# A change to a kernel

A Trainium2 kernel in raw Bass. Each change is traced through the code before it is run; then its result is given, and at the end why.

## The inputs

From the reference program:

~~~python
kernel_name = 'mk_conv_seq_d2_conv_nhwc256_r4_d6868b'
~~~

The reference program's inputs, by name, type and shape:

~~~text
x: float32 [1, 64, 64, 64]
L0_conv_sin_i: float32 [1, 64, 16]
L0_conv_cos_i: float32 [1, 64, 16]
L0_conv_sin_j: float32 [1, 64, 16]
L0_conv_cos_j: float32 [1, 64, 16]
L0_conv_gia: float32 [64]
L0_conv_bia: float32 [64]
L0_conv_gib: float32 [64]
L0_conv_bib: float32 [64]
L0_conv_Wq_i: float32 [64, 64]
L0_conv_Wkv_i: float32 [64, 128]
L0_conv_Wo_i: float32 [64, 64]
L0_conv_bo_i: float32 [64]
L0_conv_gja: float32 [64]
L0_conv_bja: float32 [64]
L0_conv_gjb: float32 [64]
L0_conv_bjb: float32 [64]
L0_conv_Wq_j: float32 [64, 64]
L0_conv_Wkv_j: float32 [64, 128]
L0_conv_Wo_j: float32 [64, 64]
L0_conv_bo_j: float32 [64]
L1_conv_ln1_w: float32 [64]
L1_conv_ln1_b: float32 [64]
L1_conv_in_proj_w: float32 [328, 64]
L1_conv_conv_w: float32 [192, 4]
L1_conv_conv_b: float32 [192]
L1_conv_dt_bias: float32 [8]
L1_conv_A_log: float32 [8]
L1_conv_D_param: float32 [8]
L1_conv_ssm_norm_w: float32 [128]
L1_conv_out_proj_w: float32 [64, 128]
L1_conv_ff_g: float32 [64]
L1_conv_ff_v: float32 [64, 64]
L1_conv_ff_b: float32 [64]
L1_conv_ln2_w: float32 [64]
L1_conv_ln2_b: float32 [64]
L1_conv_fc1_g: float32 [64]
L1_conv_fc1_v: float32 [64, 64]
L1_conv_fc1_b: float32 [64]
L1_conv_fc2_g: float32 [64]
L1_conv_fc2_v: float32 [64, 64]
L1_conv_fc2_b: float32 [64]
~~~

## The kernel

This version passes the check below. Parts that the changes do not touch are left out, as marked.

~~~python
from contextlib import ExitStack
import numpy as np
import concourse.bass as bass
from concourse import mybir
F32 = mybir.dt.float32
ALU = mybir.AluOpType
ACT = mybir.ActivationFunctionType
AX = mybir.AxisListType.X
P = 128
GRID = 64
DIM = 64
HEADS, HD = 4, 16
SSM_H, SSM_P, STATE = 8, 16, 32
INNER = SSM_H * SSM_P
LN_EPS = 1e-5
TILES = GRID // 2
CT = 8
CHUNKS = TILES // CT
CW = CT * GRID
ATT_CHUNKS = 2 * CHUNKS
PAIRS = ATT_CHUNKS * CT // 2
ATT_STEPS = 40
CONSTS = dict(ident=P, swap_sign=1, head_mask=HEADS, v_mask=P, tri=GRID, tri_quarter=GRID,
              later=P, ident2=GRID, mean_bd=P, sp_mask=2)
PARAMS = dict(wqkv_j=3 * DIM, wqkv_i=3 * DIM, cos_j=GRID, sin_j=GRID, cos_i=GRID,
              sin_i=GRID, wo_j=P, wo_i=P, w_xbc=INNER + 2 * STATE, tap_a=INNER + 2 * STATE, tap_b=INNER + 2 * STATE,
              w_dt=SSM_H, w_z=2 * P, w_out=2 * P, norm_w=2 * P, ff_vt=DIM, fc1_vt=P, fc2_vt=P,
              ff_v=DIM, fc1_v=DIM, fc2_v=DIM, conv_bx=INNER, dt_bias=SSM_H, a_log=SSM_H, d_par=SSM_H)
COLS = dict(ga_j=1, ba_j=1, gb_j=1, bb_j=1, ga_i=1, ba_i=1, gb_i=1, bb_i=1, bo_j=1, bo_i=1, ln1_w=1,
            ln1_b=1, ln2_w=1, ln2_b=1, ff_g=1, ff_b=1, fc1_g=1, fc1_b=1, fc2_g=1, fc2_b=1, conv_bbc=1)
def offsets(widths):
    at, out = 0, {}
    for name, w in widths.items():
        out[name] = (at, at + w)
        at += w
    return out, at
FOLD_STEP = 6
XT_STEP = (26, 29, 32, 35)
UT_STEP = (29, 32, 35, 38)
XP_STEP = (31, 31, 33, 33, 36, 36, 37, 37)
def attention_uses():
    steps = {-1: [("k", 0), ("q", 0), ("v", 0), ("vt0", 0), ("vt1", 0)]}
    for n in range(PAIRS):
        g, slot = divmod(n, 4)
        uses = []
        if g + 1 < ATT_CHUNKS:
            uses += [(k, g + 1) for k in (("k", "q"), ("v",), ("vt0",), ("vt1",))[slot]]
        if slot == 2 and 2 <= g < 2 + CHUNKS:
            uses.append(("yt", g - 2))
        if slot == 3 and g >= 1:
            uses.append(("wo", g - 1))
        if n == FOLD_STEP:
            uses.append(("fold", 0))
        steps[n] = uses
    for n in range(PAIRS, ATT_STEPS):
        steps[n] = []
    for n in range(ATT_STEPS):
        steps[n] += [("ut", q) for q in range(CHUNKS) if UT_STEP[q] == n]
        steps[n] += [("xt", q) for q in range(CHUNKS) if XT_STEP[q] == n]
        steps[n] += [("xp", k) for k, at in enumerate(XP_STEP) if at == n]
    steps[PAIRS + 2].append(("wo", ATT_CHUNKS - 1))
    return steps
GROUPS = ((0, 8), (8, 16), (16, 24), (24, 28), (28, 32))
SQUARE_STEP = (20, 22, 27, 31, 33)
PROJ_STEP = (22, 24, 29, 32, 34)
NORM_STEP = (25, 27, 32, 35, 37)
MLP_STEPS = ((28, 29, 30), (28, 30, 31), (37, 38, 39), (37, 38, 39), (38, 39, 40))
TAIL_STEP = 33
SSM_STEPS = 41
LAPS = 3
SOFTPLUS_STEP = 8
DT_STEP = 37
DT_PARTS = ((0, 2 * len(XP_STEP)), (2 * len(XP_STEP), TILES))
def ssm_uses():
    before = [("bc", 0), ("z0", 0), ("z1", 0)]
    steps = {m: [] for m in range(SSM_STEPS)}
    for m in range(TILES // 2 - len(XP_STEP)):
        steps[m].append(("xp", len(XP_STEP) + m))
    for c in range(1, CHUNKS):
        steps[CT * (c - 1)].append(("bc", c))
        steps[CT * (c - 1) + 4].append(("z0", c))
        steps[CT * (c - 1) + 5].append(("z1", c))
    for o in range(len(GROUPS)):
        steps[PROJ_STEP[o]] += [("ms", o), ("op", o)]
        steps[PROJ_STEP[o] + 1].append(("yo", o))
    for o in range(len(GROUPS)):
        for kind, at in zip(("f1", "f2", "fo"), MLP_STEPS[o]):
            steps[at].append((kind, o))
        steps[NORM_STEP[o]].append(("ht", o))
    return before, steps
def build(nc, x, consts, params, cols, out):
    co, n_consts = offsets(CONSTS)
# ... lines 93 to 102 left out
    turned = nc.dram_tensor("attention_j_turned", (GRID, GRID, DIM), F32, kind="Internal").ap()
    turned_w = turned.rearrange("i (u t j) c -> t i u (j c)", t=2, j=2)
    turned_r = turned.rearrange("(u t i) j c -> t i j u c", t=2, i=2)
    with ExitStack() as ctx:
        def sb(name, shape, where=ctx):
            return where.enter_context(nc.sbuf_tensor(name, shape, F32))
        def sem(name):
            return ctx.enter_context(nc.semaphore(name))
        bank = [ctx.enter_context(nc.psum_tensor(f"bank{b}", [P, CW], F32)) for b in range(8)]
        RING, SCORE, PT, OZ = bank[0:2], bank[2:4], bank[4:6], bank[6:8]
        DEC, YT = (bank[2], bank[3], bank[7]), bank[4:6]
        GB = (bank[6][:, 0:4 * GRID], bank[6][:, 4 * GRID:8 * GRID])
        def bank_of(r):
            tail = (RING[tail_at % 2], RING[(tail_at + 1) % 2]) + DEC
            return RING[r % 2] if r < tail_at else tail[(r - tail_at) % len(tail)]
        c_sb = sb("c_sb", [P, n_consts])
        p_sb = sb("p_sb", [P, n_params])
        l_sb = sb("l_sb", [P, n_cols])
        def cst(name):
            return c_sb[:, co[name][0]:co[name][1]]
        def par(name):
            return p_sb[:, po[name][0]:po[name][1]]
        def col(name, a=0, b=P):
            return l_sb[a:b, lo[name][0]:lo[name][1]]
# ... lines 127 to 157 left out
        q_bd = sb("q_bd", [P, 2, CT, 2, GRID], att)
        k_bd = sb("k_bd", [P, 2, HEADS, CW], att)
        v_bd = sb("v_bd", [P, 2, CT, P], att)
        s_max = sb("s_max", [P, 2, 8], att)
# ... lines 162 to 169 left out
        rot_cos = sb("rot_cos", [P, 2, CW], att)
        rot_sin = sb("rot_sin", [P, 2, CW], att)
        rot_swap = sb("rot_swap", [P, 2, CW], att)
        k_rot = sb("k_rot", [P, CW], att)
        v_dup = sb("v_dup", [P, CT, 2, GRID], att)
# ... lines 175 to 226 left out
        xn_ready = sem("xn_ready")
        ln_sum = sem("ln_sum")
        ln_negmean = sem("ln_negmean")
        ln_centred = sem("ln_centred")
        ln_squared = sem("ln_squared")
        ln_var = sem("ln_var")
        ln_log = sem("ln_log")
        ln_rstd = sem("ln_rstd")
        ln_done = sem("ln_done")
        ln_turned = sem("ln_turned")
        ring_filled = sem("ring_filled")
        rotated = sem("rotated")
        swapped = sem("swapped")
        q_ready = sem("q_ready")
        k_added = sem("k_added")
        k_ready = sem("k_ready")
        v_duped = sem("v_duped")
        v_ready = sem("v_ready")
        scored = sem("scored")
        s_maxed = sem("s_maxed")
        s_centred = sem("s_centred")
        exped = sem("exped")
        p_turned = sem("p_turned")
        p_copied = sem("p_copied")
        av_done = sem("av_done")
# ... lines 252 to 304 left out
        def filled(eng, use):
            r = ring_at[use]
            eng.wait_ge(ring_filled, r + 1)
            return bank_of(r)
        def drained(eng, use):
            kind, g = use
            signal, count = {
                "v": (v_duped, g + 1), "k": (rotated, 4 * g + 2), "q": (rotated, 4 * g + 4), "vt0": (v_ready, 2 * g + 1),
                "vt1": (v_ready, 2 * g + 2), "wo": (wo_biased, g + 1), "yt": (y_turned, g + 1),
                "xt": (x1_ready, g + 1), "ut": (u2_ready, g + 1), "bc": (bc_biased, g + 1),
                "z0": (z_ready, 2 * g + 1), "z1": (z_ready, 2 * g + 2), "xp": (dtv_ready, g + 1),
                "ms": (rms_logged, g + 1), "op": (y_normed, g + 1), "yo": (z1_ready, g + 1),
                "ht": (h_ready, g + 1), "f1": (f1_ready, g + 1), "f2": (f2_ready, g + 1),
                "fo": (o_added, g + 1), "fold": (w_out_ready, 1)}[kind]
            eng.wait_ge(signal, count)
        def ln_tiles(m):
            if m >= 2 * CHUNKS:
                return GROUPS[m - 2 * CHUNKS]
            return CT * (m % CHUNKS), CT * (m % CHUNKS) + CT
        def x_tiles(first, end):
            return x_tok[:, first // 2:end // 2, :].rearrange("p u n -> p (u n)")
        def in_chunk(o):
            return slice(GRID * (GROUPS[o][0] % CT), GRID * (GROUPS[o][0] % CT + GROUPS[o][1] - GROUPS[o][0]))
        def side(o):
            return min(o, 1) if o != 2 else 0
        def tiled(ap):
            return ap.rearrange("p (t j) -> p t j", j=GRID)
        def x_of(layer, q):
            return x_tok[:, 4 * q:4 * q + 4, :].rearrange("p u n -> p (u n)")
        def groups(ap):
            return ap.rearrange("p (a c) -> p a c", c=DIM)
        def xn_cols(d, c, sp):
            if d == 0:
                flat = xn_t[:, :, :, :].rearrange("p t s (k r) -> p (t s) k r", r=2)
                return flat[:, :, CT * c:CT * c + CT, sp].rearrange("p i k -> p k i")
            return xn_t[:, CT * c:CT * c + CT, sp, :]
        def wide(ap, n=CT):
            return ap.unsqueeze(1).broadcast_to([ap.shape[0], n, ap.shape[1]])
        def deep(ap, n):
            return ap.unsqueeze(2).broadcast_to([ap.shape[0], ap.shape[1], n])
        HALVES = [(tau, ip) for tau in range(2) for ip in range(2)]
        def part_of(tile, q, tau, ip):
            return tile[64 * tau:64 * tau + 64, 4 * q:4 * q + 4, DIM * ip:DIM * ip + DIM]
        def store(eng, o, tau):
            first, end = GROUPS[o]
            for ip in range(2):
                eng.dma_start(out_v[tau, ip, :, first // 2:end // 2],
                              x_tok[64 * tau:64 * tau + 64, first // 2:end // 2, DIM * ip:DIM * ip + DIM]).then_inc(out_done, 16)
        @block.sync
        def _(sp):
            for q in range(CHUNKS):
                for tau, ip in HALVES:
                    sp.dma_start(part_of(x_tok, q, tau, ip), x_v[tau, ip, :, 4 * q:4 * q + 4]).then_inc(x_in[q], 16)
                if q == 1:
                    sp.dma_start(c_sb[:, :], consts).then_inc(consts_in, 16)
            sp.dma_start(l_sb[:, :], cols).then_inc(cols_in, 16)
            late = po["w_xbc"][0]
            sp.dma_start(p_sb[:, :late], params[:, :late]).then_inc(params_in, 16)
            sp.dma_start(p_sb[:, late:], params[:, late:]).then_inc(late_in, 16)
            def swap(g):
                sp.wait_ge(rotated, 4 * g + 4)
                if g >= 1:
                    sp.wait_ge(k_added, g)
                    sp.wait_ge(q_ready, 2 * g)
                for odd in range(2):
                    sp.dma_start(rot_swap[odd:P:2, :, :], rot_sin[1 - odd:P:2, :, :]).then_inc(swapped, 16)
            for g in range(CHUNKS - 1):
                swap(g)
            for g in range(CHUNKS):
                swap(CHUNKS - 1 + g)
                sp.wait_ge(y_turned, g + 1)
                for tau in range(2):
                    sp.dma_start(turned_w[tau, :, 4 * g:4 * g + 4],
                                 y_tok[64 * tau:64 * tau + 64, g, :].rearrange("p (u n) -> p u n", u=4)).then_inc(turned_out, 16)
            sp.wait_ge(turned_out, 32 * CHUNKS)
            for q in range(CHUNKS):
                if q == 1:
                    swap(ATT_CHUNKS - 1)
                for tau, ip in HALVES:
                    sp.dma_start(part_of(back, q, tau, ip), turned_r[tau, ip, :, 4 * q:4 * q + 4]).then_inc(back_in[q], 16)
            sp.wait_ge(u_starts, 3)
            for q in range(CHUNKS):
                sp.wait_ge(u2_ready, q + 1)
                for dst, half, shift in ((ut_a, 1, 1), (ut_b, 0, 2), (ut_b, 1, 3)):
                    for m in range(2):
                        src = u2[64 * m:64 * m + 64, q, :].rearrange("p (t j) -> p t j", j=GRID)
                        sp.dma_start(dst[64 * half:64 * half + 64, CT * q:CT * q + CT, m, shift:GRID],
                                     src[:, :, 0:GRID - shift]).then_inc(ut_in[q], 16)
            for o in range(len(GROUPS)):
                sp.wait_ge(o_added, o + 1)
                store(sp, o, 0)
                if o < CHUNKS - 2:
                    store(sp, o, 1)
            sp.wait_ge(out_done, 64 * len(GROUPS))
        @block.tensor
        def _(pe):
            def mm(dst, lhsT, rhs, start=True, stop=True):
                return pe.matmul(dst, lhsT, rhs, start=start, stop=stop, skip_group_check=True)
            pe.wait_ge(consts_in, 16)
            def turn(dst, src, n=4):
                for k in range(n):
                    last = pe.transpose(dst[:, P * k:P * k + P], src[:, P * k:P * k + P], cst("ident"))
                return last
# ... lines 408 to 415 left out
            def take(use):
                r = ring_at[use]
                tail = 2 + len(DEC)
                if r >= tail_at + tail:
                    drained(pe, order[r - tail])
                elif r >= tail_at + 2:
                    pe.wait_ge(dec_exped, TILES)
                elif r >= 2:
                    drained(pe, order[r - 2])
                return bank_of(r)
            def att_use(use):
                kind, g = use
                if kind in ("xt", "ut", "xp"):
                    ssm_use(use)
                    return
                dst = take(use)
                d, c = divmod(g, CHUNKS)
                if kind in ("q", "k", "v"):
                    at = DIM * ("q", "k", "v").index(kind)
                    for m in range(2):
                        last = mm(dst[64 * m:64 * m + 64, :], w_att[d][:, at:at + DIM], xn_cols(d, c, m))
                elif kind in ("vt0", "vt1"):
                    if kind == "vt0":
                        pe.wait_ge(v_duped, g + 1)
                    half = int(kind[2])
                    last = turn(dst, v_dup[:, 4 * half:4 * half + 4, :, :].rearrange("p t r j -> p (t r j)"))
                elif kind == "wo":
                    pe.wait_ge(o_ready, 4 * g + 4)
                    last = mm(dst[:, :], par("wo_j" if d == 0 else "wo_i"),
                              o_t[:, g % 2, :, :].rearrange("p t j -> p (t j)"))
                elif kind == "yt":
                    pe.wait_ge(y_ready, g + 1)
                    last = turn(dst, y_t[:, 0, g, :])
                elif kind == "fold":
                    pe.wait_ge(out_scaled, 1)
                    for hh in range(2):
                        last = mm(dst[:, DIM * hh:DIM * hh + DIM], w_ops[:, P * hh:P * hh + P], par("ff_vt"))
                last.then_inc(ring_filled, 1)
            def ssm_use(use):
# ... lines 455 to 484 left out
                elif kind == "ms":
                    w = in_chunk(c)
                    if c < CHUNKS - 1:
                        pe.wait_ge(squares_added, c + 1)
                    else:
                        pe.wait_ge(y_squared, c + 1)
                    for hh in range(1 if c < CHUNKS - 1 else 2):
                        last = mm(dst[:, 0:w.stop - w.start], cst("mean_bd"), y_sq[:, hh, w], start=hh == 0,
                                  stop=c < CHUNKS - 1 or hh == 1)
                elif kind == "op":
                    w = in_chunk(c)
# ... lines 496 to 522 left out
            for n in range(ATT_STEPS):
                if n < PAIRS:
                    g, slot = divmod(n, 4)
                    if slot == 0:
                        pe.wait_ge(q_ready, 2 * g + 2)
                        pe.wait_ge(k_ready, 4 * g + 4)
                    if n >= 2:
# ... lines 530 to 571 left out
            for m in range(SSM_STEPS):
# ... lines 573 to 579 left out
                if 0 <= e < TILES:
# ... lines 581 to 588 left out
                    for hh in range(2):
                        at = P * (e % 4) + GRID * hh
                        for term in range(2):
                            for h4 in range(4):
                                h = 4 * hh + h4
                                xs = (dtx, x_bd)[term][:, k % 2, e % 4, h, :, :].rearrange("p s n -> p (s n)")
                                rhs = d_ident[:, h, :] if term else mix[:, e % LAPS, h, :]
                                last = mm(YT[k % 2][32 * h4:32 * h4 + 32, at:at + GRID], xs, rhs,
                                          start=term == 0, stop=term == 1)
                    last.then_inc(y_summed, 1)
                if m < TILES and m % 4 == 0:
                    k, c = m // 4, m // CT
                    if m % CT == 0:
# ... lines 602 to 614 left out
        def wait_ln_turned(eng, m):
            if m < CHUNKS:
                eng.wait_ge(ln_turned, m + 1)
            elif m < 2 * CHUNKS:
                filled(eng, ("ut", m - CHUNKS))
            else:
                filled(eng, ("ht", m - 2 * CHUNKS))
        def ln_shape(m):
            n = ln_tiles(m)[1] - ln_tiles(m)[0]
            return n, GRID * n
        def ln_vector_a(v, m):
            src = x_tiles(*ln_tiles(m))
            n, w = ln_shape(m)
            v.tensor_reduce(ln_s[:, m, 0:n], groups(src), AX, ALU.add).then_inc(ln_sum, 1)
            v.wait_ge(ln_sum, m + 1)
            v.tensor_scalar(ln_n[:, m, 0:n], ln_s[:, m, 0:n], -1.0 / DIM, None, ALU.mult).then_inc(ln_negmean, 1)
            v.wait_ge(ln_negmean, m + 1)
            v.tensor_tensor(groups(cen[:, m % 2, 0:w]), groups(src), deep(ln_n[:, m, 0:n], DIM), ALU.add).then_inc(ln_centred, 1)
        def ln_scalar_a(a, m):
            n, w = ln_shape(m)
            a.wait_ge(ln_centred, m + 1)
            if m >= 2:
                a.wait_ge(ln_var, m - 1)
            a.activation(sqr[:, m % 2, 0:w], cen[:, m % 2, 0:w], ACT.Square).then_inc(ln_squared, 1)
        def ln_vector_b(v, m):
            n, w = ln_shape(m)
            v.wait_ge(ln_squared, m + 1)
            v.tensor_reduce(ln_v[:, m, 0:n], groups(sqr[:, m % 2, 0:w]), AX, ALU.add).then_inc(ln_var, 1)
        def ln_scalar_b(a, m):
            n, w = ln_shape(m)
            a.wait_ge(ln_var, m + 1)
            a.activation(ln_l[:, m, 0:n], ln_v[:, m, 0:n], ACT.Ln, bias=eps_col[:, 0:1], scale=1.0 / DIM).then_inc(ln_log, 1)
            a.wait_ge(ln_log, m + 1)
            a.activation(ln_r[:, m, 0:n], ln_l[:, m, 0:n], ACT.Exp, scale=-0.5).then_inc(ln_rstd, 1)
        def ln_vector_c(v, m):
            n, w = ln_shape(m)
            v.wait_ge(ln_rstd, m + 1)
            if m >= 2:
                wait_ln_turned(v, m - 2)
            v.tensor_tensor(groups(xhat[:, m % 2, 0:w]), groups(cen[:, m % 2, 0:w]), deep(ln_r[:, m, 0:n], DIM), ALU.mult)\
                .then_inc(ln_done, 1)
        @block.vector
        def _(v):
# ... lines 658 to 673 left out
            def late_weights():
                v.wait_ge(late_in, 16)
                v.wait_ge(cols_in, 16)
                v.tensor_tensor(w_ops[:, :], par("w_out"), par("norm_w"), ALU.mult).then_inc(out_scaled, 1)
                for k, n in enumerate(("ff", "fc1", "fc2")):
                    v.tensor_tensor(nrm_q[:, k, :], par(f"{n}_v"), par(f"{n}_v"), ALU.mult).then_inc(nrm_sq, 1)
                v.wait_ge(nrm_sq, 3)
                v.tensor_reduce(nrm_s[:, :], nrm_q[:, :, :], AX, ALU.add).then_inc(nrm_sum, 1)
                v.tensor_scalar(d_half[:, :], par("d_par"), 0.5, None, ALU.mult).then_inc(d_ready, 1)
                v.tensor_tensor(w_xdt[:, 0:INNER], par("w_xbc")[:, 0:INNER], par("tap_a")[:, 0:INNER], ALU.mult).then_inc(taps_ready, 1)
                v.tensor_copy(w_xdt[:, INNER:INNER + SSM_H], par("w_dt")).then_inc(taps_ready, 1)
                v.tensor_tensor(w_xb[:, :], par("w_xbc")[:, 0:INNER], par("tap_b")[:, 0:INNER], ALU.mult).then_inc(taps_ready, 1)
                v.tensor_tensor(w_bca[:, :], par("w_xbc")[:, INNER:], par("tap_a")[:, INNER:], ALU.mult).then_inc(taps_ready, 1)
                v.tensor_tensor(w_bcb[:, :], par("w_xbc")[:, INNER:], par("tap_b")[:, INNER:], ALU.mult).then_inc(taps_ready, 1)
            def late_scales():
                v.wait_ge(nrm_rs, 1)
                for k, n in enumerate(("ff", "fc1", "fc2")):
                    v.tensor_tensor(nrm_g[:, k:k + 1], nrm_r[:, k:k + 1], col(f"{n}_g"), ALU.mult).then_inc(nrm_ready, 1)
                v.wait_ge(a_exped, 1)
                v.tensor_scalar(a_neg[:, :], a_exp[:, :], -1.0, None, ALU.mult).then_inc(a_ready, 1)
                v.wait_ge(d_ready, 1)
                v.tensor_tensor(d_ident[:, :, :], wide(cst("ident2"), SSM_H), deep(d_half[:, :], GRID), ALU.mult)\
                    .then_inc(d_ident_ready, 1)
            def dt_slices(part):
                cols_of = slice(SSM_H * DT_PARTS[part][0], SSM_H * DT_PARTS[part][1])
                return [dt_tmp[:, k, cols_of] for k in range(5)], [dt_fin[:, k, cols_of] for k in range(2)]
            def softplus_a(part):
                T, F = dt_slices(part)
                v.wait_ge(dtv_ready, DT_PARTS[part][1] // 2)
                v.scalar_tensor_tensor(T[1], T[0], -1.0, T[0], ALU.mult, ALU.max).then_inc(dt_chain, 1)
            def softplus_b(part):
                T, F = dt_slices(part)
                v.wait_ge(dt_act, 3 * part + 1)
                v.tensor_scalar(F[1], F[0], 1.0, None, ALU.add).then_inc(dt_chain, 1)
                v.wait_ge(dt_chain, 6 * part + 2)
                v.scalar_tensor_tensor(T[3], F[1], -1.0, F[0], ALU.add, ALU.subtract).then_inc(dt_chain, 1)
            def softplus_c(part):
                T, F = dt_slices(part)
# ... lines 712 to 723 left out
            def xp_use(n):
                src = filled(v, ("xp", n))[:, 0:2 * (INNER + SSM_H)].rearrange("p (t w) -> p t w", t=2)
                v.wait_ge(y_turned, CHUNKS)
                v.tensor_tensor(xv[:, 2 * n:2 * n + 2, :], src[:, :, 0:INNER], wide(par("conv_bx"), 2), ALU.add).then_inc(xv_ready, 1)
                v.tensor_tensor(dt_tmp[:, 0, 2 * SSM_H * n:2 * SSM_H * (n + 1)].rearrange("p (t h) -> p t h", t=2),
                                src[:, :, INNER:INNER + SSM_H], wide(par("dt_bias"), 2), ALU.add).then_inc(dtv_ready, 1)
            def att_use(use):
                kind, g = use
                if kind in ("k", "q"):
                    slot = ("k", "q").index(kind)
                    src = filled(v, use)
                    if g >= 1:
                        if slot == 0:
                            v.wait_ge(k_added, g)
                            v.wait_ge(swapped, 32 * g)
                        else:
                            v.wait_ge(q_ready, 2 * g)
                    for dst, table in ((rot_cos, par("cos_" + "ji"[g // CHUNKS])), (rot_sin, sin_s[g // CHUNKS][:, :])):
                        v.tensor_tensor(dst[:, slot, :].rearrange("p (t j) -> p t j", j=GRID),
                                        src[:, :].rearrange("p (t j) -> p t j", j=GRID), wide(table), ALU.mult)\
                            .then_inc(rotated, 1)
                elif kind in ("vt0", "vt1"):
                    half = int(kind[2])
                    src = filled(v, use)
                    if half == 0 and g >= 2:
                        v.wait_ge(av_done, 4 * (g - 2) + 4)
                    v.tensor_tensor(v_bd[:, g % 2, 4 * half:4 * half + 4, :],
                                    src[:, :].rearrange("p (t n) -> p t n", n=P), wide(cst("v_mask"), 4), ALU.mult)\
                        .then_inc(v_ready, 1)
                elif kind == "xt":
                    src = filled(v, use)
                    v.wait_ge(x_halved, g + 1)
                    v.scalar_tensor_tensor(x_of(0, g), src[:, :], 0.5, flat_back[g], ALU.mult, ALU.add).then_inc(x1_ready, 1)
                    v.wait_ge(x1_ready, g + 1)
                    ln_vector_a(v, CHUNKS + g)
                elif kind == "xp":
                    xp_use(g)
                elif kind == "fold":
                    src = filled(v, use)
                    for hh in range(2):
                        for s in range(2):
                            last = v.tensor_scalar(w_ofd[:, hh, s, :], src[:, DIM * hh:DIM * hh + DIM],
                                                   cst("sp_mask")[:, s:s + 1], None, ALU.mult)
                    last.then_inc(w_out_ready, 1)
            for use in att_steps[-1]:
                att_use(use)
            for n in range(ATT_STEPS):
                if n == FOLD_STEP - 1:
                    late_weights()
                if n == FOLD_STEP + 1:
                    late_scales()
                g = (n - 8) // 4
                if (n % 4 == 0 and 0 <= g < ATT_CHUNKS - 1) or n == PAIRS + 3:
                    g = min(g, ATT_CHUNKS - 1) if n < PAIRS else ATT_CHUNKS - 1 - (n == PAIRS)
                    v.wait_ge(wo_biased, g + 1)
                    v.scalar_tensor_tensor(y_t[:, g // CHUNKS, g % CHUNKS, :], wo_e[:, :], 1.0, wo_b[:, :], ALU.min, ALU.add)\
                        .then_inc(y_ready, 1)
                if n < PAIRS:
                    v.wait_ge(scored, n + 1)
                    sc = SCORE[n % 2][:, :].rearrange("p (h j) -> p h j", j=GRID)
                    v.tensor_reduce(s_max[:, n % 2, :], sc, AX, ALU.max).then_inc(s_maxed, 1)
                    v.wait_ge(s_maxed, n + 1)
                    if n >= 2:
                        v.wait_ge(exped, n - 1)
                    v.tensor_tensor(s_cen[:, n % 2, :, :], sc, deep(s_max[:, n % 2, :], GRID), ALU.subtract)\
                        .then_inc(s_centred, 1)
                for use in att_steps[n][:1]:
                    att_use(use)
                e = n - 3
                if 0 <= e < PAIRS:
                    g, slot = divmod(e, 4)
                    v.wait_ge(z_inverted, e + 1)
                    if slot == 0 and g >= 2:
                        filled(v, ("wo", g - 2))
                    v.tensor_tensor(o_t[:, g % 2, 2 * slot:2 * slot + 2, :].rearrange("p t j -> p (t j)"),
                                    OZ[e % 2][:, 0:128], z_inv[:, e % 2, :], ALU.mult).then_inc(o_ready, 1)
                for use in att_steps[n][1:]:
# ... lines 801 to 806 left out
                if n == XT_STEP[0] + 1:
                    filled(v, ("vt1", ATT_CHUNKS - 1))
                    v.wait_ge(turned_out, 32 * CHUNKS)
                    v.memset(ut_a[64:128, :, :, 0:1], 0.0).then_inc(u_starts, 1)
# ... lines 811 to 818 left out
            def z_use(use):
                hh, c = int(use[0][1]), use[1]
                src = filled(v, use)
                v.wait_ge(z_tanh, 2 * c + hh + 1)
                if c >= 2:
                    v.wait_ge(gated, 2 * (c - 2) + 2)
                v.scalar_tensor_tensor(z_s[:, c % 2, hh, :, :].rearrange("p t j -> p (t j)"), z_th[:, hh, :], 1.0, src[:, :],
                                       ALU.add, ALU.mult).then_inc(z_ready, 1)
            def bc_silu(c):
                v.wait_ge(bc_tanh, c + 1)
                if c >= 2:
                    v.wait_ge(g_scored, 2 * (c - 2) + 2)
                for dst, rows, ready in ((b_s, slice(0, 64), b_ready), (c_s, slice(64, 128), c_ready)):
                    v.scalar_tensor_tensor(dst[:, c % 2, :], b_c[rows, 1, :], 1.0, b_c[rows, 0, :], ALU.add, ALU.mult)\
                        .then_inc(ready, 1)
            def x_silu(k):
                v.wait_ge(xth_ready, k + 1)
                at = xv[:, 4 * k:4 * k + 4, :].rearrange("p t n -> p (t n)")
                v.scalar_tensor_tensor(at, xth[k % 2].rearrange("p t n -> p (t n)"), 1.0, at, ALU.add, ALU.mult)\
                    .then_inc(xs_ready, 1)
# ... lines 839 to 843 left out
            for m in range(SSM_STEPS):
# ... lines 845 to 853 left out
                k, rest = divmod(m - 6, 4)
                if m == TILES + 1 or (rest == 0 and 0 <= k < TILES // 4 - 1):
                    k = TILES // 4 - 1 if m == TILES + 1 else k
                    c = k // 2
                    v.wait_ge(y_summed, 4 * k + 4)
# ... lines 859 to 891 left out
                if m == SOFTPLUS_STEP + 2:
                    softplus_c(1)
                if m % CT == 1 and m // CT + 1 < CHUNKS:
                    bc_silu(m // CT + 1)
                if m % 2 == 1 and m // 2 + 2 < TILES // 4:
                    x_silu(m // 2 + 2)
                if m < TILES and m % 4 == 0:
                    k = m // 4
                    v.wait_ge(g_scored, k + 1)
# ... lines 901 to 909 left out
        def _(a):
# ... lines 911 to 924 left out
            def late_weights():
                a.wait_ge(late_in, 16)
                a.activation(a_exp[:, :], par("a_log"), ACT.Exp).then_inc(a_exped, 1)
                a.wait_ge(nrm_sum, 1)
                a.activation(nrm_l[:, :], nrm_s[:, :], ACT.Ln).then_inc(nrm_log, 1)
                a.wait_ge(nrm_log, 1)
                a.activation(nrm_r[:, :], nrm_l[:, :], ACT.Exp, scale=-0.5).then_inc(nrm_rs, 1)
            def att_use(use):
                kind, g = use
                if kind == "v":
                    src = filled(a, use)
                    if g >= 1:
                        filled(a, ("vt1", g - 1))
                    a.activation(v_dup[:, :, :, :], src[:, :].rearrange("p (t j) -> p t j", j=GRID).unsqueeze(2)
                                 .broadcast_to([P, CT, 2, GRID]), ACT.Identity).then_inc(v_duped, 1)
                elif kind == "wo":
                    src = filled(a, use)
                    if g >= 1:
                        a.wait_ge(y_ready, g)
                    bias = col("bo_" + "ji"[g // CHUNKS])
                    a.activation(wo_e[:, :], src[:, :], ACT.Exp, bias=bias).then_inc(wo_exped, 1)
                    a.wait_ge(wo_exped, g + 1)
                    a.activation(wo_b[:, :], src[:, :], ACT.Relu, bias=bias).then_inc(wo_biased, 1)
                elif kind == "ut":
                    src = filled(a, use)
                    a.wait_ge(turned_out, 32 * CHUNKS)
                    a.activation(u2[:, g, :], src[:, :], ACT.Identity, bias=col("ln1_b"), scale=col("ln1_w")).then_inc(u2_ready, 1)
                    a.wait_ge(u2_ready, g + 1)
                    for m in range(2):
                        a.activation(ut_a[0:64, CT * g:CT * g + CT, m, :],
                                     u2[64 * m:64 * m + 64, g, :].rearrange("p (t j) -> p t j", j=GRID), ACT.Identity)\
                            .then_inc(ut_here, 1)
                elif kind == "yt":
                    src = filled(a, use)
                    a.activation(y_tok[:, g, :], src[:, :], ACT.Identity).then_inc(y_turned, 1)
            def softplus_a(part):
                cols_of = slice(SSM_H * DT_PARTS[part][0], SSM_H * DT_PARTS[part][1])
                a.preload_act_table_set("natural_log_exp_and_others")
                a.wait_ge(dt_chain, 6 * part + 1)
                a.activation(dt_fin[:, 0, cols_of], dt_tmp[:, 1, cols_of], ACT.Exp, scale=-1.0).then_inc(dt_act, 1)
            def softplus_b(part):
                cols_of = slice(SSM_H * DT_PARTS[part][0], SSM_H * DT_PARTS[part][1])
                a.wait_ge(dt_chain, 6 * part + 2)
                a.activation(dt_tmp[:, 2, cols_of], dt_fin[:, 1, cols_of], ACT.Ln).then_inc(dt_act, 1)
                a.wait_ge(dt_act, 3 * part + 2)
                a.activation(dt_tmp[:, 4, cols_of], dt_tmp[:, 2, cols_of], ACT.Exp, scale=-1.0).then_inc(dt_act, 1)
            def expand_k(g):
                a.wait_ge(k_added, g + 1)
                if g >= 2:
                    a.wait_ge(scored, 4 * (g - 2) + 4)
                for h in range(HEADS):
                    a.activation(k_bd[:, g % 2, h, :], k_rot[:, :], ACT.Identity, scale=cst("head_mask")[:, h:h + 1])\
                        .then_inc(k_ready, 1)
            a.wait_ge(consts_in, 16)
            expand_k(0)
            for use in att_steps[-1]:
                att_use(use)
            for n in range(ATT_STEPS):
                for use in att_steps[n][:1]:
                    att_use(use)
                e = n - 1
                if 0 <= e < PAIRS:
                    a.wait_ge(p_turned, e + 1)
                    if e >= 2:
                        a.wait_ge(av_done, e - 1)
                    a.activation(prob_t[:, e % 2, :, :].rearrange("p k n -> p (k n)"), PT[e % 2][:, :], ACT.Identity)\
                        .then_inc(p_copied, 1)
                if n < PAIRS:
                    a.wait_ge(s_centred, n + 1)
                    if n >= 2:
                        a.wait_ge(p_turned, n - 1)
                    a.activation(prob[:, n % 2, :, :].rearrange("p k n -> p (k n)"),
                                 s_cen[:, n % 2, :, :].rearrange("p h j -> p (h j)"), ACT.Exp).then_inc(exped, 1)
                for use in att_steps[n][1:]:
                    att_use(use)
                e = n - 2
                if 0 <= e < PAIRS:
                    a.wait_ge(av_done, e + 1)
                    a.activation(z_log[:, e % 2, :], OZ[e % 2][:, 128:256], ACT.Ln).then_inc(z_logged, 1)
                    a.wait_ge(z_logged, e + 1)
                    if e >= 2:
                        a.wait_ge(o_ready, e - 1)
                    a.activation(z_inv[:, e % 2, :], z_log[:, e % 2, :], ACT.Exp, scale=-1.0).then_inc(z_inverted, 1)
                g = n // 4 + 1
                if n % 4 == 2 and g < ATT_CHUNKS:
                    expand_k(g)
                if n == FOLD_STEP:
                    late_weights()
                if n == DT_STEP:
                    softplus_a(0)
                if n == DT_STEP + 1:
                    softplus_b(0)
                for q in range(CHUNKS):
                    if n == XT_STEP[q]:
                        ln_scalar_a(a, CHUNKS + q)
                    if n == XT_STEP[q] + 1:
                        ln_scalar_b(a, CHUNKS + q)
            def bc_use(c):
                src = filled(a, ("bc", c))
                if c >= 1:
                    a.wait_ge(c_ready, c)
                a.activation(b_c[:, 0, :], src[:, :], ACT.Identity, bias=col("conv_bbc")).then_inc(bc_biased, 1)
                a.wait_ge(bc_biased, c + 1)
                a.activation(b_c[:, 1, :], b_c[:, 0, :], ACT.Tanh, scale=0.5).then_inc(bc_tanh, 1)
            def z_use(use):
                hh, c = int(use[0][1]), use[1]
                src = filled(a, use)
                if c >= 1:
                    a.wait_ge(z_ready, 2 * (c - 1) + hh + 1)
                a.activation(z_th[:, hh, :], src[:, :], ACT.Tanh, scale=0.5).then_inc(z_tanh, 1)
            def x_tanh(k):
                a.wait_ge(xv_ready, 2 * k + 2)
                if k >= 2:
                    a.wait_ge(xs_ready, k - 1)
                a.activation(xth[k % 2], xv[:, 4 * k:4 * k + 4, :], ACT.Tanh, scale=0.5).then_inc(xth_ready, 1)
            def spread_x(k):
                a.wait_ge(xs_ready, k + 1)
                if k >= 2:
                    a.wait_ge(y_summed, 4 * (k - 2) + 4)
                for s in range(2):
                    rows = slice(64 * s, 64 * s + 64)
                    a.activation(x_bd[rows, k % 2, :, :, s, :].rearrange("p t h n -> p (t h) n"),
                                 xv[rows, 4 * k:4 * k + 4, :].rearrange("p t (h n) -> p (t h) n", h=SSM_H), ACT.Identity)\
                        .then_inc(x_bd_ready, 1)
# ... lines 1049 to 1055 left out
            for m in range(SSM_STEPS):
# ... lines 1057 to 1092 left out
                if m == 0:
                    spread_x(1)
                if m % 4 == 3 and 2 <= (m + 1) // 4 < TILES // 4:
                    spread_x((m + 1) // 4)
                if m % 2 == 0 and m // 2 + 2 < TILES // 4:
                    x_tanh(m // 2 + 2)
                if m == SOFTPLUS_STEP:
# ... lines 1100 to 1116 left out
        def _(gp):
# ... lines 1118 to 1121 left out
            gp.memset(xn_t[64:65, :, :, :], 1.0).then_inc(xn_ones, 1)
            gp.wait_ge(xn_ones, 2)
            gp.wait_ge(consts_in, 16)
            gp.wait_ge(params_in, 16)
            gp.wait_ge(cols_in, 16)
            for d, n in enumerate("ji"):
                gp.tensor_scalar(w_att[d][:, 0:DIM], par(f"wqkv_{n}")[:, 0:DIM], col(f"ga_{n}"), None, ALU.mult).then_inc(w_scaled, 1)
                gp.tensor_scalar(w_att[d][:, DIM:3 * DIM], par(f"wqkv_{n}")[:, DIM:3 * DIM], col(f"gb_{n}"), None, ALU.mult)\
                    .then_inc(w_scaled, 1)
            for d, n in enumerate("ji"):
                gp.tensor_scalar(sin_s[d][:, :], par(f"sin_{n}"), cst("swap_sign"), None, ALU.mult).then_inc(sin_signed, 1)
            def rotary(g):
                gp.wait_ge(swapped, 32 * g + 32)
                gp.wait_ge(rotated, 4 * g + 4)
                if g >= 1:
                    gp.wait_ge(q_ready, 2 * g)
                    gp.wait_ge(k_ready, 4 * g)
                gp.tensor_tensor(k_rot[:, :], rot_cos[:, 0, :], rot_swap[:, 0, :], ALU.add).then_inc(k_added, 1)
                if g >= 2:
                    gp.wait_ge(scored, 4 * (g - 2) + 4)
                gp.wait_ge(k_added, g + 1)
                for m in range(2):
                    rows = slice(64 * m, 64 * m + 64)
                    if m:
                        gp.wait_ge(q_ready, 2 * g + m)
                    gp.tensor_tensor(q_bd[rows, g % 2, :, m, :], rot_cos[rows, 1, :].rearrange("p (t j) -> p t j", j=GRID),
                                     rot_swap[rows, 1, :].rearrange("p (t j) -> p t j", j=GRID), ALU.add).then_inc(q_ready, 1)
            for g in range(ATT_CHUNKS):
                rotary(g)
            gp.wait_ge(q_ready, 2 * ATT_CHUNKS)
            for q in range(CHUNKS):
                quarter = back[:, 4 * q:4 * q + 4, :].rearrange("p u n -> p (u n)")
                gp.wait_ge(back_in[q], 64)
                gp.tensor_scalar(quarter, quarter, 0.5, -1.0, ALU.mult, ALU.add).then_inc(halved, 1)
                gp.wait_ge(halved, q + 1)
                gp.wait_ge(x_in[q], 64)
                gp.tensor_tensor(quarter, quarter, x_of(0, q), ALU.add).then_inc(x_halved, 1)
            gp.wait_ge(y_ready, ATT_CHUNKS)
            gp.memset(dtx[:, :, :, :, :, :], 0.0).then_inc(ssm_zeroed, 1)
            gp.memset(x_bd[:, :, :, :, :, :], 0.0).then_inc(ssm_zeroed, 1)
            gp.wait_ge(ssm_zeroed, 2)
            gp.wait_ge(dt_ready, 2)
            def scale_x(k, s):
                gp.wait_ge(xs_ready, k + 1)
                if k >= 2:
                    gp.wait_ge(y_summed, 4 * (k - 2) + 4)
                rows = slice(64 * s, 64 * s + 64)
                gp.tensor_tensor(dtx[rows, k % 2, :, :, s, :].rearrange("p t h n -> p (t h) n"),
                                 xv[rows, 4 * k:4 * k + 4, :].rearrange("p t (h n) -> p (t h) n", h=SSM_H),
                                 dt_fin[rows, 1, 4 * SSM_H * k:4 * SSM_H * (k + 1)].unsqueeze(2).broadcast_to([64, 4 * SSM_H, SSM_P]),
                                 ALU.mult).then_inc(dtx_ready, 1)
            before, count = ssm_zeroed, 2
            for m in range(SSM_STEPS):
                if m < TILES:
# ... lines 1176 to 1182 left out
                    before, count = a_masked, m + 1
                for k, sp in {1: ((0, 0), (0, 1))}.get(m, (((m + 1) // 4, (m + 1) % 4),) if m >= 3 and (m + 1) % 4 < 2 else ()):
                    if k < TILES // 4:
                        gp.wait_ge(before, count)
                        scale_x(k, sp)
                        before, count = dtx_ready, 2 * k + sp + 1
                if m - 2 in SQUARE_STEP[0:CHUNKS - 1]:
                    c = SQUARE_STEP.index(m - 2)
                    gp.wait_ge(before, count)
                    gp.wait_ge(y_squared, c + 1)
                    gp.tensor_tensor(y_sq[:, 0, :], y_sq[:, 0, :], y_sq[:, 1, :], ALU.add).then_inc(squares_added, 1)
                    before, count = squares_added, c + 1
def constants():
# ... lines 1196 to 1199 left out
    def put(name, value):
        c[:, co[name][0]:co[name][1]] = value
    put("ident", np.eye(P))
    put("swap_sign", np.where(row % 2 == 1, -1.0, 1.0)[:, None])
    put("head_mask", (pos[:, None] // HD) == np.arange(HEADS)[None, :])
    m = np.arange(P)
    put("v_mask", half[:, None] == (m[None, :] // HD % 2))
# ... lines 1207 to 1210 left out
    put("ident2", pos[:, None] == t[None, :])
    sp = row // SSM_P % 2
    put("mean_bd", (sp[:, None] == half[None, :]) / INNER)
    put("sp_mask", sp[:, None] == np.arange(2)[None, :])
    return c
def stack(*rows):
    a = np.concatenate(rows, axis=0)
    return np.concatenate([a, np.zeros((P - a.shape[0], a.shape[1]), a.dtype)], axis=0)
def two(w):
    z = np.zeros_like(w)
    return np.concatenate([np.concatenate([w, z], 1), np.concatenate([z, w], 1)], 0)
def pack(inp):
# ... lines 1223 to 1228 left out
    def put(name, value):
        p[:, po[name][0]:po[name][1]] = value
    def put_col(name, value):
        c[:value.shape[0], lo[name][0]] = value
    pair = np.arange(HD) ^ 1
    for d in "ji":
        wq, wkv = l0(f"Wq_{d}"), l0(f"Wkv_{d}")
        wk, wv = wkv[:, :DIM], wkv[:, DIM:]
        put(f"wqkv_{d}", stack(np.concatenate([wq, wk, wv], 1)))
        wo = l0(f"Wo_{d}").reshape(HD, HEADS, DIM).transpose(1, 0, 2).reshape(DIM, DIM)
        put(f"wo_{d}", two(wo))
        put(f"cos_{d}", np.tile(l0(f"cos_{d}")[0].T, (2 * HEADS, 1)))
        put(f"sin_{d}", np.tile(l0(f"sin_{d}")[0].T[pair], (2 * HEADS, 1)))
        for k in ("ga", "ba", "gb", "bb"):
            put_col(f"{k}_{d}", l0(k[0] + d + k[1]))
        put_col(f"bo_{d}", np.tile(l0(f"bo_{d}"), 2))
# ... lines 1245 to 1261 left out
    for n in ("ff", "fc1", "fc2"):
        put(f"{n}_v", np.concatenate([l1(f"{n}_v")] * 2, 0))
        put_col(f"{n}_g", np.tile(l1(f"{n}_g"), 2))
        put_col(f"{n}_b", np.tile(l1(f"{n}_b"), 2))
# ... lines 1266 to 1269 left out
    for n in ("ln1_w", "ln1_b", "ln2_w", "ln2_b"):
        put_col(n, np.tile(l1(n), 2))
# ... lines 1272 to 1274 left out
def kernel(**inputs):
    import concourse.bacc as bacc
    from concourse.bass_utils import run_bass_kernel_spmd
    inp = {k: np.asarray(v) for k, v in inputs.items()}
    params, cols = pack(inp)
    arrays = {"x": np.ascontiguousarray(inp["x"]), "consts": constants(), "params": params, "cols": cols}
    nc = bacc.Bacc("TRN2", target_bir_lowering=False, num_devices=1)
    aps = {n: nc.dram_tensor(n, a.shape, mybir.dt.from_np(a.dtype), kind="ExternalInput").ap() for n, a in arrays.items()}
    out = nc.dram_tensor("out", (1, GRID, GRID, DIM), F32, kind="ExternalOutput").ap()
    build(nc, out=out, **aps)
    r = run_bass_kernel_spmd(nc, [arrays], core_ids=[0])
    return r.results[0]["out"]
~~~

## The check

Each version is built for the chip and then run in the instruction-level simulator with its race detector on. The run must end, and the outputs must be finite and agree with the reference within bounds. A version can fail by a data race, a semaphore race, a deadlock, NaN or inf, wrong values, a read of memory that it has not written, or a refusal by the build. The simulator fills memory that was never written with NaN and refuses most reads of bytes that still belong to an earlier tile.

## Change 1, to the kernel above

~~~diff
--- before.py
+++ after.py
@@ -34,6 +34,7 @@
         out[name] = (at, at + w)
         at += w
     return out, at
+WO_STEP = (8, 12, 16, 20, 24, 28, 31, 34)
 FOLD_STEP = 6
 XT_STEP = (26, 29, 32, 35)
 UT_STEP = (29, 32, 35, 38)
@@ -47,18 +48,16 @@
             uses += [(k, g + 1) for k in (("k", "q"), ("v",), ("vt0",), ("vt1",))[slot]]
         if slot == 2 and 2 <= g < 2 + CHUNKS:
             uses.append(("yt", g - 2))
-        if slot == 3 and g >= 1:
-            uses.append(("wo", g - 1))
         if n == FOLD_STEP:
             uses.append(("fold", 0))
         steps[n] = uses
     for n in range(PAIRS, ATT_STEPS):
         steps[n] = []
     for n in range(ATT_STEPS):
+        steps[n] += [("wo", g) for g in range(ATT_CHUNKS) if WO_STEP[g] == n]
         steps[n] += [("ut", q) for q in range(CHUNKS) if UT_STEP[q] == n]
         steps[n] += [("xt", q) for q in range(CHUNKS) if XT_STEP[q] == n]
         steps[n] += [("xp", k) for k, at in enumerate(XP_STEP) if at == n]
-    steps[PAIRS + 2].append(("wo", ATT_CHUNKS - 1))
     return steps
 GROUPS = ((0, 8), (8, 16), (16, 24), (24, 28), (28, 32))
 SQUARE_STEP = (20, 22, 27, 31, 33)
@@ -236,7 +235,8 @@
         ln_turned = sem("ln_turned")
         ring_filled = sem("ring_filled")
         rotated = sem("rotated")
-        swapped = sem("swapped")
+        k_swapped = sem("k_swapped")
+        q_swapped = sem("q_swapped")
         q_ready = sem("q_ready")
         k_added = sem("k_added")
         k_ready = sem("k_ready")
@@ -362,12 +362,14 @@
             sp.dma_start(p_sb[:, :late], params[:, :late]).then_inc(params_in, 16)
             sp.dma_start(p_sb[:, late:], params[:, late:]).then_inc(late_in, 16)
             def swap(g):
-                sp.wait_ge(rotated, 4 * g + 4)
-                if g >= 1:
-                    sp.wait_ge(k_added, g)
-                    sp.wait_ge(q_ready, 2 * g)
-                for odd in range(2):
-                    sp.dma_start(rot_swap[odd:P:2, :, :], rot_sin[1 - odd:P:2, :, :]).then_inc(swapped, 16)
+                for kq in range(2):
+                    sp.wait_ge(rotated, 4 * g + 2 * kq + 2)
+                    if g >= 1:
+                        sp.wait_ge(k_added, g)
+                        sp.wait_ge(q_ready, 2 * g)
+                    for odd in range(2):
+                        sp.dma_start(rot_swap[odd:P:2, kq, :], rot_sin[1 - odd:P:2, kq, :])\
+                            .then_inc((k_swapped, q_swapped)[kq], 16)
             for g in range(CHUNKS - 1):
                 swap(g)
             for g in range(CHUNKS):
@@ -734,9 +736,10 @@
                     src = filled(v, use)
                     if g >= 1:
                         if slot == 0:
+                            v.wait_ge(k_swapped, 32 * g)
                             v.wait_ge(k_added, g)
-                            v.wait_ge(swapped, 32 * g)
                         else:
+                            v.wait_ge(q_swapped, 32 * g)
                             v.wait_ge(q_ready, 2 * g)
                     for dst, table in ((rot_cos, par("cos_" + "ji"[g // CHUNKS])), (rot_sin, sin_s[g // CHUNKS][:, :])):
                         v.tensor_tensor(dst[:, slot, :].rearrange("p (t j) -> p t j", j=GRID),
@@ -772,9 +775,8 @@
                     late_weights()
                 if n == FOLD_STEP + 1:
                     late_scales()
-                g = (n - 8) // 4
-                if (n % 4 == 0 and 0 <= g < ATT_CHUNKS - 1) or n == PAIRS + 3:
-                    g = min(g, ATT_CHUNKS - 1) if n < PAIRS else ATT_CHUNKS - 1 - (n == PAIRS)
+                if n - 1 in WO_STEP:
+                    g = WO_STEP.index(n - 1)
                     v.wait_ge(wo_biased, g + 1)
                     v.scalar_tensor_tensor(y_t[:, g // CHUNKS, g % CHUNKS, :], wo_e[:, :], 1.0, wo_b[:, :], ALU.min, ALU.add)\
                         .then_inc(y_ready, 1)
@@ -968,11 +970,11 @@
                 a.activation(dt_tmp[:, 2, cols_of], dt_fin[:, 1, cols_of], ACT.Ln).then_inc(dt_act, 1)
                 a.wait_ge(dt_act, 3 * part + 2)
                 a.activation(dt_tmp[:, 4, cols_of], dt_tmp[:, 2, cols_of], ACT.Exp, scale=-1.0).then_inc(dt_act, 1)
-            def expand_k(g):
+            def expand_k(g, heads=range(HEADS)):
                 a.wait_ge(k_added, g + 1)
                 if g >= 2:
                     a.wait_ge(scored, 4 * (g - 2) + 4)
-                for h in range(HEADS):
+                for h in heads:
                     a.activation(k_bd[:, g % 2, h, :], k_rot[:, :], ACT.Identity, scale=cst("head_mask")[:, h:h + 1])\
                         .then_inc(k_ready, 1)
             a.wait_ge(consts_in, 16)
@@ -995,6 +997,9 @@
                         a.wait_ge(p_turned, n - 1)
                     a.activation(prob[:, n % 2, :, :].rearrange("p k n -> p (k n)"),
                                  s_cen[:, n % 2, :, :].rearrange("p h j -> p (h j)"), ACT.Exp).then_inc(exped, 1)
+                g = n // 4 + 1
+                if n % 4 == 3 and g < ATT_CHUNKS:
+                    expand_k(g, range(2, 4))
                 for use in att_steps[n][1:]:
                     att_use(use)
                 e = n - 2
@@ -1007,7 +1012,7 @@
                     a.activation(z_inv[:, e % 2, :], z_log[:, e % 2, :], ACT.Exp, scale=-1.0).then_inc(z_inverted, 1)
                 g = n // 4 + 1
                 if n % 4 == 2 and g < ATT_CHUNKS:
-                    expand_k(g)
+                    expand_k(g, range(0, 2))
                 if n == FOLD_STEP:
                     late_weights()
                 if n == DT_STEP:
@@ -1131,8 +1136,8 @@
             for d, n in enumerate("ji"):
                 gp.tensor_scalar(sin_s[d][:, :], par(f"sin_{n}"), cst("swap_sign"), None, ALU.mult).then_inc(sin_signed, 1)
             def rotary(g):
-                gp.wait_ge(swapped, 32 * g + 32)
-                gp.wait_ge(rotated, 4 * g + 4)
+                gp.wait_ge(k_swapped, 32 * g + 32)
+                gp.wait_ge(rotated, 4 * g + 1)
                 if g >= 1:
                     gp.wait_ge(q_ready, 2 * g)
                     gp.wait_ge(k_ready, 4 * g)
@@ -1140,6 +1145,8 @@
                 if g >= 2:
                     gp.wait_ge(scored, 4 * (g - 2) + 4)
                 gp.wait_ge(k_added, g + 1)
+                gp.wait_ge(q_swapped, 32 * g + 32)
+                gp.wait_ge(rotated, 4 * g + 3)
                 for m in range(2):
                     rows = slice(64 * m, 64 * m + 64)
                     if m:
~~~

### Trace

1. Hunks in order.
- `WO_STEP` is added: eight attention steps, one per `wo` use.
- `attention_uses` drops the slot-3 `wo` entry and the `PAIRS + 2` entry, and places `wo` from `WO_STEP`. This touches the ring banks, `ring_at` and `order`.
- `swapped` becomes `k_swapped` and `q_swapped`.
- SP `swap(g)` becomes two halves over `rot_sin`/`rot_swap` index `kq`.
- The vector k and q uses wait on their own swap semaphore.
- The `y_t` operation moves to `n - 1 in WO_STEP`.
- `expand_k` takes a heads range. Heads 0,1 run at `n % 4 == 2` and heads 2,3 at `n % 4 == 3`.
- `rotary` splits its waits between the k and q additions.

2. Placement of `wo`. The old steps were 7, 11, 15, 19, 23, 27, 31, 34. The new ones are 8, 12, 16, 20, 24, 28, 31, 34. All eight indices occur once, below `ATT_STEPS` = 40. Step 31 remains `[wo6, xp0, xp1]` because `wo` is appended ahead of `xp`. Step 34 remains `[wo7]`. Ring order changes from `vt1, wo, k, q` to `vt1, k, q, wo` for `wo` 0 to 4; around step 28 it is still `vt0_7, xt0, vt1_7, wo5`.

3. Is `wo`'s input ready? PE waits `o_ready, 4 * g + 4`. The vector engine makes entry e at n = e+3, so g=0 needs step 6, g=4 needs 22, g=5 needs 26, g=6 needs 30 and g=7 needs 34. For g=7, e=31 needs `z_inverted` 32, which the scalar engine gives at step 33, before it blocks on `filled(wo7)` at 34. No cycle.

4. Could the two-bank ring deadlock? Order near step 8 is `fold, vt1_2, k3, q3, wo0, v3, vt0_3, yt0, vt1_3, k4, q4, wo1`.
- `take(wo0)` waits `rotated` 14 (k3), from the vector engine's first use of step 8.
- `take(v3)` waits `rotated` 16, after vector o_t entry 5, which needs `z_inverted` 6 from scalar step 7.
- `take(vt0_3)` waits `wo_biased` 1, from scalar step 8.
- `take(wo1)` waits `rotated` 18, from the first vector use of step 12.
Each condition comes from no later step. At 28 the scalar engine meets `wo5` as its first use, before the `prob_t` copy. Its bank needs `x1_ready` 1 from vector step 26. The PE body is partly left out, but `v` at slot 1 already stands in the same scalar first-use position, so its PE position is not a new kind of dependency.

5. Buffers around `wo`. Vector `y_t` operations run at n = 9, 13, 17, 21, 25, 29, 32, 35 with g = 0 to 7. Scalar `wo` g waits `y_ready, g` before overwriting `wo_e`: `wo1` at 12 needs step 9, `wo6` at 31 needs 29, and `wo7` at 34 needs 32. `o_t` reuse calls `filled(v, ("wo", g - 2))` at n=4g+3: g=2 at 11 after `wo0` at 8, and g=7 at 31 after `wo5` at 28. Both hold.

6. Consumers of `y_t`. `yt` 0 to 3 run at 10, 14, 18, 22 and need `y_ready` 1 to 4, supplied at 9, 13, 17, 21. For `xt`, the PE branch is left out in `ssm_use`. Its natural needs of 5, 6, 7, 8 at steps 26, 29, 32, 35 meet vector steps 25, 29, 32, 35, each operation standing at the start of its step. SP's `y_turned` waits therefore release `swap(4)` after step 10, ahead of its need near step 14.

7. Swap DMAs. For k, g=0: `rotated` 2, two DMAs on odd/even partitions, `k_swapped` 32. At g=3: `rotated` 14, `k_added` 3, `q_ready` 6, then total 128. At g=7: `rotated` 30, total 256. Could increments of two groups mix? The Trainium skill's DMA page warns that two in-flight DMAs sharing a semaphore make intermediate counts meaningless. Here the next k pair waits for `k_added, g`, which follows `k_swapped, 32 * g`; the next q pair waits for `q_ready, 2 * g`, which follows `q_swapped, 32 * g`. Every wait is for the full total of a group and no later group can be in flight.

8. Reads and overwrites of rotary slots. The k addition reads `rot_cos[:, 0]`, made by increment 4g+1, and `rot_swap[:, 0]`, covered by `k_swapped`. The q addition reads `rot_cos[:, 1]`, made by increment 4g+3, and `rot_swap[:, 1]`, covered by `q_swapped`. Both dimensions match the vector loop, cosine first. Before writing g again, vector k waits `k_swapped` 32g and `k_added` g; vector q waits `q_swapped` 32g and `q_ready` 2g. That closes the DMA's reads of `rot_sin` and Pool's reads of `rot_cos`. SP overwrites `rot_swap` only after `k_added` g or `q_ready` 2g. Even if the vector engine wrote k of the next group while q is being swapped, that is a different middle index, different bytes.

9. Could the split make Pool and SP wait on each other? The k swap of g needs rotary g-1; Pool's k of g needs that swap and `k_ready` 4g. SP's q swap needs only vector q of g plus older completions. Pool's q wait comes after `k_added` is issued, so the scalar expansion is not held. No cycle.

10. Expansion of k. `expand_k(g)` now runs at steps 4g-2 and 4g-1, two increments each, so `k_ready` reaches 4g+4 before PE's wait at step 4g. For g=7 these are 26 and 27, total 32. `expand_k(0)` uses the default four heads. `k_rot` is rewritten only after `k_ready, 4 * g`, now counting the second half. `k_bd[g % 2]` is guarded in both calls by `scored, 4 * (g - 2) + 4`. Operands are the former ones.

11. Does later storage reuse catch the delayed reads? `k_rot`'s last read moves from scalar step 26 to 27. `ut_a` is cleared by the vector engine at n=27 after `filled(v, ("vt1", ATT_CHUNKS - 1))` and `turned_out`, which names neither `k_ready` nor a scalar operation after the delayed heads. Overlap between `ut_a` and `k_rot` would be a race, but the lines allocating `ut_a` are left out, so no overlap is shown. The wait on `vt1` is what a reuse of `v_dup` would need, not of `k_rot`. Pool's `dtx` and `x_bd` clears wait `y_ready` 8, long after step 27.

12. Weighing. No printed line gives a fault: counts, ring order and slots all close. The riskiest new access is Pool's k addition starting before q is rotated; it is closed by `gp.wait_ge(k_swapped, 32 * g + 32)` together with `rotated, 4 * g + 1`. The residual risk is the unseen allocation in step 11. The forecast is a pass.

Verdict before the run: it passes the check (chance of passing: 77 in 100).

### Result

The version passed the check.

## Why change 1 passed

A near version failed with a semaphore race:

~~~text
SemaphoreRace: Pool (I-4170) waits for semaphore $137 swapped >= 32, which can be met by SP (I-73) (incremented it to 16), SP (I-74) (incremented it to 32) and also by SP (I-76) (incremented it to 48), SP (I-77) (incremented it to 64): on hardware the wait may pass after either.
~~~

From that version to this one:

~~~diff
--- before.py
+++ after.py
@@ -236,5 +236,6 @@
         ring_filled = sem("ring_filled")
         rotated = sem("rotated")
-        swapped = sem("swapped")
+        k_swapped = sem("k_swapped")
+        q_swapped = sem("q_swapped")
         q_ready = sem("q_ready")
         k_added = sem("k_added")
@@ -368,5 +369,6 @@
                         sp.wait_ge(q_ready, 2 * g)
                     for odd in range(2):
-                        sp.dma_start(rot_swap[odd:P:2, kq, :], rot_sin[1 - odd:P:2, kq, :]).then_inc(swapped, 16)
+                        sp.dma_start(rot_swap[odd:P:2, kq, :], rot_sin[1 - odd:P:2, kq, :])\
+                            .then_inc((k_swapped, q_swapped)[kq], 16)
             for g in range(CHUNKS - 1):
                 swap(g)
@@ -734,8 +736,9 @@
                     src = filled(v, use)
                     if g >= 1:
-                        v.wait_ge(swapped, 64 * g)
                         if slot == 0:
+                            v.wait_ge(k_swapped, 32 * g)
                             v.wait_ge(k_added, g)
                         else:
+                            v.wait_ge(q_swapped, 32 * g)
                             v.wait_ge(q_ready, 2 * g)
                     for dst, table in ((rot_cos, par("cos_" + "ji"[g // CHUNKS])), (rot_sin, sin_s[g // CHUNKS][:, :])):
@@ -1134,5 +1137,5 @@
                 gp.tensor_scalar(sin_s[d][:, :], par(f"sin_{n}"), cst("swap_sign"), None, ALU.mult).then_inc(sin_signed, 1)
             def rotary(g):
-                gp.wait_ge(swapped, 64 * g + 32)
+                gp.wait_ge(k_swapped, 32 * g + 32)
                 gp.wait_ge(rotated, 4 * g + 1)
                 if g >= 1:
@@ -1143,5 +1146,5 @@
                     gp.wait_ge(scored, 4 * (g - 2) + 4)
                 gp.wait_ge(k_added, g + 1)
-                gp.wait_ge(swapped, 64 * g + 64)
+                gp.wait_ge(q_swapped, 32 * g + 32)
                 gp.wait_ge(rotated, 4 * g + 3)
                 for m in range(2):
~~~

The easiest place to break was the completion count of the split swap. `swap(g)` now issues the k pair and then the q pair, and nothing makes the q pair wait for the k pair to land: for g = 0 the q pair waits only for `rotated` 4. Both pairs can be in flight together.

The near version counted both on `swapped`. Its message says Pool's wait `swapped >= 32` can be met by SP I-73 and I-74 (to 16 and 32) and also by I-76 and I-77 (to 48 and 64). Only `swap` increments `swapped`, so its first four increments are the k pair and the q pair of g = 0; the only Pool wait for 32 is `gp.wait_ge(swapped, 64 * g + 32)` at g = 0. Increments from the q pair could fill that count while k data was still landing, and the k addition would read stale `rot_swap[:, 0, :]`.

The passing version selects `(k_swapped, q_swapped)[kq]`, so `gp.wait_ge(k_swapped, 32 * g + 32)` counts k DMAs only. Within one semaphore, the next group is held back by `k_added, g` or `q_ready, 2 * g`, and both follow Pool's wait for the previous total.

The deciding rule, that an intermediate count shared by DMAs in flight proves nothing, is in the message and in the Trainium skill's DMA page.

The trace in hindsight. The forecast was right. Step 7 decided it: it cites the shared-semaphore hazard and shows that each group's full total is reached before the next group on that semaphore is issued. Step 9 holds: SP runs in order, so the q swap also stands behind the k swap's waits, but its own waits, `rotated` 4g+4, `k_added` g and `q_ready` 2g, already cover them, and no cycle follows. Step 4's PE position and step 6's `xt` branch rested on left-out lines. Step 11 left open whether `k_rot` overlaps `ut_a`, whose allocation is not printed; the pass settles in the simulator that no race was found there, and settles nothing about the chip.

To carry over. When one group of DMAs is split into two that can be in flight together, check that every wait on a partial total counts only its own DMAs, and that the next increments on that semaphore are ordered after the wait or after the increments it counts.
